# Pre-layernorm masked multi-head graph attention with a residual, over 128 graphs

A Trainium2 kernel in raw Bass, and a series of changes to it. Each change is traced through the code, then its result is given.

The kernel handles 128 samples of 128 rows by 384 features as a software pipeline over five engine programs, each made of unrolled first steps, a hardware loop of eight samples a trip and unrolled last steps. At step `s` each engine serves several samples at once, with statistics, normalisation, the transposes of `h_rows` and the Q, K and V projections running some samples ahead of the attention for sample `s`. Projection operands are split into a high and a low F32R part and multiplied in three passes, while Q and K are projected for groups of four samples. The Sync engine loads `x` and `adj` and stores the output, the Scalar queue loads weights and biases, and ring buffers in SBUF and shared PSUM banks pass data on. Semaphores that count finished samples, heads, tiles or transfers order producers, consumers and slot reuse.

## The reference

~~~python
import numpy as np
import jax
import jax.numpy as jnp
def _softmax(x, axis=-1):
    return jax.nn.softmax(x, axis=axis)
def _gelu(x):
    return jax.nn.gelu(x, approximate=True)
def _silu(x):
    return jax.nn.silu(x)
def _sigmoid(x):
    return jax.nn.sigmoid(x)
def _layernorm(x, axis=-1, eps=1e-05):
    m = jnp.mean(x, axis=axis, keepdims=True)
    v = jnp.var(x, axis=axis, keepdims=True)
    return (x - m) / jnp.sqrt(v + eps)
def _scatter_add(tgt, idx, src, axis=0):
    return tgt.at[idx].add(src)
def _segment_sum(src, seg, n):
    return jax.ops.segment_sum(src, seg, n)
kernel_name = 'mk_adj_preln_d1_adj_r2_c2107b'
def setup_inputs(seed: int=0):
    np.random.seed(seed)
    _w = jnp.asarray
    def _rec_inputs():
        import jax
        import jax.numpy as jnp
        _gk = jax.random.key(seed)
        x = -0.0001538 + 1 * jax.random.normal(jax.random.fold_in(_gk, 1), (128, 128, 384), jnp.float32)
        _a = jax.random.bernoulli(jax.random.fold_in(_gk, 2), 0.03125, (128, 128, 128))
        _a = jnp.logical_or(_a, jnp.eye(128, dtype=bool))
        adj = _a
        return (x, adj)
    x, adj = _rec_inputs()
    def _L0_gnn_setup():
        import jax, jax.numpy as jnp
        import numpy as np
        B, S, H = (4, 1024, 384)
        NUM_HEADS = 6
        HEAD_SIZE = H // NUM_HEADS
        NEG = -9000000000000000.0
        def _heads(x):
            b, s, _ = x.shape
            return x.reshape(b, s, NUM_HEADS, HEAD_SIZE).transpose(0, 2, 1, 3)
        key = jax.random.key(seed)
        ks = jax.random.split(key, 10)
        seq_inputs = jax.random.normal(ks[0], (B, S, H), dtype=jnp.float32)
        gm = jax.random.randint(ks[1], (B, S, S), 0, 2) > 0
        graph_mask = gm | jnp.eye(S, dtype=bool)[None]
        sc = 1.0 / np.sqrt(H)
        Wq = jax.random.normal(ks[2], (H, H), dtype=jnp.float32) * sc
        bq = jnp.zeros((H,), dtype=jnp.float32)
        Wk = jax.random.normal(ks[3], (H, H), dtype=jnp.float32) * sc
        bk = jnp.zeros((H,), dtype=jnp.float32)
        Wv = jax.random.normal(ks[4], (H, H), dtype=jnp.float32) * sc
        bv = jnp.zeros((H,), dtype=jnp.float32)
        Wf = jax.random.normal(ks[5], (H, H), dtype=jnp.float32) * sc
        bf = jnp.zeros((H,), dtype=jnp.float32)
        return {'seq_inputs': seq_inputs, 'Wq': Wq, 'bq': bq, 'Wk': Wk, 'bk': bk, 'Wv': Wv, 'bv': bv, 'Wf': Wf, 'bf': bf, 'graph_mask': graph_mask}
    _L0_gnn_all = _L0_gnn_setup()
    _L0_gnn_in = {k: v for k, v in _L0_gnn_all.items() if k in ('Wq', 'bq', 'Wk', 'bk', 'Wv', 'bv', 'Wf', 'bf')}
    del _L0_gnn_all
    return {'x': x, 'adj': adj, 'L0_gnn_Wq': _L0_gnn_in['Wq'], 'L0_gnn_bq': _L0_gnn_in['bq'], 'L0_gnn_Wk': _L0_gnn_in['Wk'], 'L0_gnn_bk': _L0_gnn_in['bk'], 'L0_gnn_Wv': _L0_gnn_in['Wv'], 'L0_gnn_bv': _L0_gnn_in['bv'], 'L0_gnn_Wf': _L0_gnn_in['Wf'], 'L0_gnn_bf': _L0_gnn_in['bf']}
def reference(x, adj, L0_gnn_Wq, L0_gnn_bq, L0_gnn_Wk, L0_gnn_bk, L0_gnn_Wv, L0_gnn_bv, L0_gnn_Wf, L0_gnn_bf):
    import jax
    import jax.numpy as jnp
    def _L0_gnn_ref(seq_inputs, Wq, bq, Wk, bk, Wv, bv, Wf, bf, graph_mask):
        import jax, jax.numpy as jnp
        import numpy as np
        B, S, H = (4, 1024, 384)
        NUM_HEADS = 6
        HEAD_SIZE = H // NUM_HEADS
        NEG = -9000000000000000.0
        def _heads(x):
            b, s, _ = x.shape
            return x.reshape(b, s, NUM_HEADS, HEAD_SIZE).transpose(0, 2, 1, 3)
        q = _heads(seq_inputs @ Wq + bq)
        k = _heads(seq_inputs @ Wk + bk)
        v = _heads(seq_inputs @ Wv + bv)
        scores = jnp.einsum('bhqd,bhkd->bhqk', q, k) / np.sqrt(HEAD_SIZE)
        bias = jnp.where(graph_mask, 0.0, NEG)[:, None]
        probs = jax.nn.softmax(scores + bias, axis=-1)
        ctx = jnp.einsum('bhqk,bhkd->bhqd', probs, v)
        ctx = ctx.transpose(0, 2, 1, 3).reshape(seq_inputs.shape[0], seq_inputs.shape[1], H)
        return ctx @ Wf + bf
    h = jnp.maximum(_layernorm(x, axis=-1), 0.0)
    x = x + _L0_gnn_ref(h, L0_gnn_Wq, L0_gnn_bq, L0_gnn_Wk, L0_gnn_bk, L0_gnn_Wv, L0_gnn_bv, L0_gnn_Wf, L0_gnn_bf, adj)
    return x
_drawn_inputs = setup_inputs
def setup_inputs(seed=0):
    import zlib
    import numpy as np
    out = dict(_drawn_inputs(seed))
    spreads = {'L0_gnn_bq': (0.0, 0.67),
     'L0_gnn_bk': (0.0, 0.8),
     'L0_gnn_bv': (0.0, 0.1),
     'L0_gnn_bf': (0.0, 0.1)}
    factors = {}
    for name, (base, spread) in spreads.items():
        noise = np.random.default_rng([zlib.crc32(name.encode()), seed]).standard_normal(out[name].shape)
        drawn = base * np.exp(spread * noise) if base else spread * noise
        out[name] = jnp.asarray(drawn.astype(out[name].dtype))
    for name, factor in factors.items():
        out[name] = (out[name] * factor).astype(out[name].dtype)
    return out
~~~

## The kernel

This version passes the check below.

~~~python
from contextlib import ExitStack
import concourse.bass as bass
from concourse import mybir
F32 = mybir.dt.float32
F32R = mybir.dt.float32r
U8 = mybir.dt.uint8
ALU = mybir.AluOpType
ACT = mybir.ActivationFunctionType
P = 128
RING = 8
GROUP = 4
LEAD_M = 10
LEAD_N = 9
LEAD_H = 8
LEAD_V = 4
LEAD_X = 4
NORM_EPS = 1e-5
MASKED = 9000000000000000.0
def bass_preln_graph_attention(nc, x, adj, Wq, bq, Wk, bk, Wv, bv, Wf, bf, out):
    B, S, H = x.shape
    C = H // P
    D = 64
    NH = H // D
    HALF = NH // 2
    ROOT = 0.125
    O_RING = 4
    N_RING = 4
    TILES = 2 * C
    SHARE = [[0], [1, 2], [3, 4], [5]]
    assert S == P and H == C * P and C == 3 and D * NH == H and B % RING == 0
    START, FIRST = -LEAD_M, GROUP
    LOOPS = (B - LEAD_M - FIRST) // RING
    SPLIT_W = START + 3
    AFTER, END = FIRST + RING * LOOPS, B + 1
    with ExitStack() as ctx:
        def sb(name, shape, dt=F32):
            return ctx.enter_context(nc.sbuf_tensor(name, shape, dt))
        def psum(name, shape):
            return ctx.enter_context(nc.psum_tensor(name, shape, F32))
        def sem(name):
            return ctx.enter_context(nc.semaphore(name))
        w_raw = sb("w_raw", [P, 4, C, H])
        w_hi = sb("w_hi", [P, 4, C, H], F32R)
        w_lo = sb("w_lo", [P, 4, C, H], F32R)
        bias_qk = sb("bias_qk", [P, TILES])
        bv_rows = sb("bv_rows", [P, H])
        bf_rows = sb("bf_rows", [P, H])
        ident = sb("ident", [P, P])
        minus_half = sb("minus_half", [P, 1])
        x_in = sb("x_in", [P, RING, H])
        x_bf = sb("x_bf", [P, RING, H])
        h_rows = sb("h_rows", [P, 2, H])
        hT_hi = sb("hT_hi", [P, C, RING, P], F32R)
        hT_lo = sb("hT_lo", [P, C, RING, P], F32R)
        qkT = sb("qkT", [P, TILES, 2, GROUP * P])
        v_rows = sb("v_rows", [P, RING, H])
        adj_in = sb("adj_in", [P, 2, GROUP, P], U8)
        mask = sb("mask", [P, 2, P])
        neg_scores = sb("neg_scores", [P, NH, P])
        neg_max = sb("neg_max", [P, NH])
        probs = sb("probs", [P, NH, P])
        row_sum = sb("row_sum", [P, NH])
        inv_sum = sb("inv_sum", [P, NH])
        probs_n = sb("probs_n", [P, NH, P])
        pT = sb("pT", [P, 2, NH, P])
        cT_hi = sb("cT_hi", [P, 2, C, P], F32R)
        cT_lo = sb("cT_lo", [P, 2, C, P], F32R)
        out_rows = sb("out_rows", [P, O_RING, H])
        bn = sb("bn", [P, N_RING, 6])
        mean_var = sb("mean_var", [P, N_RING, 2])
        var_eps = sb("var_eps", [P, N_RING, 1])
        rstd = sb("rstd", [P, N_RING, 1])
        shift = sb("shift", [P, N_RING, 1])
        ps_even = psum("ps_even", [P, 512])
        ps_odd = psum("ps_odd", [P, 512])
        ps_pT = psum("ps_pT", [P, 2, 512])
        ps_ctx = psum("ps_ctx", [P, 512])
        ps_hT = psum("ps_hT", [P, 512])
        ps_v = psum("ps_v", [P, 512])
        ps_qk = psum("ps_qk", [P, 512])
        w_loaded = [sem(f"w_loaded{i}") for i in range(4)]
        b_loaded = sem("b_loaded")
        x_loaded = [sem(f"x_loaded{i}") for i in range(RING)]
        adj_loaded = [sem(f"adj_loaded{i}") for i in range(2)]
        out_stored = [sem(f"out_stored{i}") for i in range(O_RING)]
        zeroed = sem("zeroed")
        consts_ready = sem("consts_ready")
        w_hi_ready = sem("w_hi_ready")
        w_lo_ready = sem("w_lo_ready")
        bn_done = sem("bn_done")
        moments = sem("moments")
        var_ready = sem("var_ready")
        rstd_done = sem("rstd_done")
        norm_ready = sem("norm_ready")
        h_ready = sem("h_ready")
        hT_ready = sem("hT_ready")
        hT_hi_ready = sem("hT_hi_ready")
        hT_split = sem("hT_split")
        qk_ready = sem("qk_ready")
        qk_drained = sem("qk_drained")
        v_ready = sem("v_ready")
        v_drained = sem("v_drained")
        x_bf_ready = sem("x_bf_ready")
        mask_ready = sem("mask_ready")
        scores_ready = sem("scores_ready")
        masked = sem("masked")
        exp_done = sem("exp_done")
        inv_ready = sem("inv_ready")
        probs_ready = sem("probs_ready")
        pT_ready = sem("pT_ready")
        pT_drained = sem("pT_drained")
        ctx_ready = sem("ctx_ready")
        cT_hi_ready = sem("cT_hi_ready")
        cT_split = sem("cT_split")
        proj_ready = sem("proj_ready")
        out_ready = sem("out_ready")
        pool_passed, dve_passed = sem("pool_passed"), sem("dve_passed")
        adj_rows = adj
        W_V, W_Q, W_K, W_F = range(4)
        w_dram = [w.rearrange("(c p) n -> p c n", p=P) for w in (Wv, Wq, Wk, Wf)]
        def count(it, s, per=1, plus=0):
            return it * (RING * per) + (s * per + plus)
        def lap(it, s, ring=RING):
            return it * (RING // ring) + (s // ring + 1)
        def wait(eng, semaphore, value):
            if not isinstance(value, int) or value > 0:
                eng.wait_ge(semaphore, value)
        def held(eng, value):
            return value if isinstance(value, int) else eng.snap(value)
        def inside(it, s):
            return not isinstance(it, int) or 0 <= s < B
        def run(eng, step):
            for s in range(START, FIRST):
                step(0, s)
            with eng.Fori(0, LOOPS) as it:
                for s in range(FIRST, FIRST + RING):
                    step(it, s)
            for s in range(AFTER, END):
                step(0, s)
        def group_tiles(it, s):
            g = s // GROUP + 1
            if isinstance(it, int) and not 0 <= g < B // GROUP:
                return []
            return [(t, it * (2 * TILES) + (g * TILES + t)) for t in SHARE[s % GROUP]]
        def out_bank(s):
            return (ps_v, ps_qk)[len(SHARE[s % GROUP]) - 1]
        def tiles_before(it, s, place):
            s -= 1
            while len(SHARE[s % GROUP]) <= place:
                s -= 1
            g = s // GROUP + 1
            return it * (2 * TILES) + (g * TILES + SHARE[s % GROUP][place] + 1)
        block = ctx.enter_context(nc.Block())
        @block.sync
        def _(sp):
            LEAD = 13
            LEAD_ADJ = 2 * GROUP
            def at(it, s):
                return held(sp, count(it, s))
            def load_x(it, s):
                if inside(it, s):
                    here = at(it, s)
                    wait(sp, x_bf_ready, count(it, s, plus=1 - RING))
                    wait(sp, h_ready, count(it, s, plus=1 - RING))
                    sp.dma_start(x_in[:, s % RING, :], x[bass.ds(here, 1), :, :].rearrange("b p n -> (b p) n")).then_inc(x_loaded[s % RING], 16)
            def load_adj(it, s):
                if inside(it, s) and s % GROUP == 0:
                    here, made = at(it, s), held(sp, count(it, s, plus=-GROUP))
                    if not isinstance(it, int):
                        sp.wait_ge(adj_loaded[s // GROUP % 2], 16)
                    wait(sp, mask_ready, made)
                    sp.dma_start(adj_in[:, s // GROUP % 2, :, :], adj_rows[:, bass.ds(here, GROUP), :]).then_inc(adj_loaded[s // GROUP % 2], 16)
            def store(it, s):
                here = at(it, s)
                wait(sp, out_ready, count(it, s, plus=1))
                sp.dma_start(out[bass.ds(here, 1), :, :].rearrange("b p n -> (b p) n"), out_rows[:, s % O_RING, :]).then_inc(out_stored[s % O_RING], 16)
            for s in range(LEAD):
                load_x(0, s)
                if s < LEAD_ADJ:
                    load_adj(0, s)
            loops = (B - LEAD) // RING
            with sp.Fori(0, loops) as it:
                for s in range(RING):
                    store(it, s)
                    load_x(it, s + LEAD)
                    load_adj(it, s + LEAD_ADJ)
            for s in range(RING * loops, B):
                store(0, s)
                load_x(0, s + LEAD)
                load_adj(0, s + LEAD_ADJ)
            for i in range(O_RING):
                sp.wait_ge(out_stored[i], 16 * (B // O_RING))
        @block.gpsimd
        def _(pool):
            pool.memset(ident[:], 0.0).then_inc(zeroed, 1)
            pool.memset(minus_half[:], -0.5).then_inc(consts_ready, 1)
            pool.wait_ge(zeroed, 1)
            pool.affine_select(out=ident[:], in_=ident[:], compare_op=ALU.not_equal, fill=1.0, base=0,
                               pattern=[[-1, P]], channel_multiplier=1).then_inc(consts_ready, 1)
            pool.wait_ge(consts_ready, 2)
            def norm_factors(it, s):
                if not inside(it, s):
                    return
                r = s % N_RING
                wait(pool, h_ready, count(it, s, plus=1 - N_RING))
                wait(pool, var_ready, count(it, s, plus=1))
                pool.tensor_tensor(rstd[:, r, :], var_eps[:, r, :], minus_half[:], ALU.pow).then_inc(rstd_done, 1)
                wait(pool, rstd_done, count(it, s, plus=1))
                pool.sem_inc(pool_passed)
                pool.tensor_scalar(shift[:, r, :], mean_var[:, r, 0:1], rstd[:, r, :], -1.0, ALU.mult, ALU.mult).then_inc(norm_ready, 1)
            def make_mask(it, s):
                if not inside(it, s):
                    return
                wait(pool, masked, count(it, s - 2, NH, NH))
                wait(pool, adj_loaded[s // GROUP % 2], lap(it, s) * 16)
                pool.sem_inc(pool_passed)
                pool.tensor_scalar(mask[:, s % 2, :], adj_in[:, s // GROUP % 2, s % GROUP, :], -1.0,
                                   MASKED / ROOT, ALU.add, ALU.mult).then_inc(mask_ready, 1)
            def add_bf(it, s):
                if not inside(it, s):
                    return
                if isinstance(it, int) and s == 0:
                    pool.wait_ge(b_loaded, 64)
                wait(pool, out_ready, count(it, s, plus=1 - RING))
                wait(pool, x_loaded[s % RING], lap(it, s) * 16)
                pool.tensor_tensor(x_bf[:, s % RING, :], x_in[:, s % RING, :], bf_rows[:], ALU.add).then_inc(x_bf_ready, 1)
            def normalise(it, s):
                if not inside(it, s):
                    return
                wait(pool, pT_ready, count(it, s))
                wait(pool, inv_ready, count(it, s, plus=1))
                pool.sem_inc(pool_passed)
                for h in range(NH):
                    last = pool.tensor_scalar(probs_n[:, h, :], probs[:, h, :], inv_sum[:, h:h + 1], 1.0,
                                              ALU.mult, ALU.mult)
                last.then_inc(probs_ready, 1)
            def step(it, s):
                make_mask(it, s + 1)
                add_bf(it, s + LEAD_X)
                normalise(it, s)
                norm_factors(it, s + LEAD_M)
            run(pool, step)
        @block.scalar
        def _(act):
            act.dma_start(w_raw[:, W_V, :, :], w_dram[W_V]).then_inc(w_loaded[W_V], 16)
            act.dma_start(w_raw[:, W_Q, :, :], w_dram[W_Q]).then_inc(w_loaded[W_Q], 16)
            with nc.allow_non_contiguous_dma("biases, a column for each chunk of features"):
                act.dma_start(bias_qk[:, 0:C], bq.rearrange("(c p) -> p c", p=P)).then_inc(b_loaded, 16)
                act.dma_start(bias_qk[:, C:TILES], bk.rearrange("(c p) -> p c", p=P)).then_inc(b_loaded, 16)
            act.dma_start(bv_rows[:], bv.rearrange("(a n) -> a n", a=1).broadcast_to([P, H])).then_inc(b_loaded, 16)
            act.dma_start(bf_rows[:], bf.rearrange("(a n) -> a n", a=1).broadcast_to([P, H])).then_inc(b_loaded, 16)
            act.dma_start(w_raw[:, W_K, :, :], w_dram[W_K]).then_inc(w_loaded[W_K], 16)
            act.dma_start(w_raw[:, W_F, :, :], w_dram[W_F]).then_inc(w_loaded[W_F], 16)
            def layer_norm(it, s):
                if not inside(it, s):
                    return
                wait(act, hT_ready, count(it, s, plus=-1))
                wait(act, x_loaded[s % RING], lap(it, s) * 16)
                wait(act, norm_ready, count(it, s, plus=1))
                act.activation(h_rows[:, s % 2, :], x_in[:, s % RING, :], ACT.Relu,
                               bias=shift[:, s % N_RING, :], scale=rstd[:, s % N_RING, :]).then_inc(h_ready, 1)
            def exps(it, s):
                if not inside(it, s):
                    return
                wait(act, probs_ready, count(it, s))
                for h in range(NH):
                    wait(act, masked, count(it, s, NH, h + 1))
                    last = act.activation(probs[:, h, :], neg_scores[:, h, :], ACT.Exp,
                                          bias=neg_max[:, h:h + 1], scale=-1.0, accum_out=row_sum[:, h:h + 1])
                last.then_inc(exp_done, 1)
            def hT_to_hi(it, s):
                if not inside(it, s):
                    return
                wait(act, hT_ready, count(it, s, plus=1))
                act.activation(hT_hi[:, :, s % RING, :], ps_hT[:, 0:H].rearrange("p (c n) -> p c n", c=C),
                               ACT.Copy).then_inc(hT_hi_ready, 1)
            def drain_qk(it, s):
                for place, (t, number) in enumerate(group_tiles(it, s)):
                    if isinstance(it, int) and number == 0:
                        act.wait_ge(b_loaded, 64)
                    wait(act, qk_ready, number + 1)
                    act.activation(qkT[:, t, (s // GROUP + 1) % 2, :], (ps_qk, ps_v)[place][:, :], ACT.Identity,
                                   bias=bias_qk[:, t:t + 1]).then_inc(qk_drained, 1)
            def drain_pT(it, s):
                if not inside(it, s):
                    return
                wait(act, pT_ready, count(it, s, plus=1))
                act.activation(pT[:, s % 2, :, :].rearrange("p (b h) n -> p b (h n)", b=2), ps_pT[:, :, 0:HALF * P],
                               ACT.Copy).then_inc(pT_drained, 1)
            def step(it, s):
                exps(it, s)
                layer_norm(it, s + LEAD_N)
                drain_qk(it, s)
                hT_to_hi(it, s + LEAD_H)
                drain_pT(it, s)
                if isinstance(it, int) and s - SPLIT_W in range(4):
                    i = s - SPLIT_W
                    act.wait_ge(w_loaded[i], 16)
                    act.activation(w_hi[:, i, :, :], w_raw[:, i, :, :], ACT.Copy).then_inc(w_hi_ready, 1)
            run(act, step)
        @block.tensor
        def _(pe):
            pe.wait_ge(consts_ready, 2)
            def three_passes(o, hi, lo, w_hi_part, w_lo_part, stationary_w=False):
                n = 0
                for c in range(C):
                    for a, w in ((hi, w_hi_part), (hi, w_lo_part), (lo, w_hi_part)):
                        lhsT, rhs = (w(c), a(c)) if stationary_w else (a(c), w(c))
                        last = pe.matmul(o, lhsT, rhs, start=(n == 0), stop=(n == 3 * C - 1))
                        n += 1
                return last
            def scores(it, s):
                if not inside(it, s):
                    return
                g = s // GROUP
                if s % GROUP == 0:
                    wait(pe, qk_drained, it * (2 * TILES) + (g + 1) * TILES)
                wait(pe, masked, count(it, s, NH))
                j = (s % GROUP) * P
                for h in range(NH):
                    rows = slice(D * (h % 2), D * (h % 2) + D)
                    bank = (ps_even, ps_odd)[h % 2]
                    last = pe.matmul(bank[:, (h // 2) * P:(h // 2 + 1) * P],
                                     qkT[rows, h // 2, g % 2, j:j + P], qkT[rows, C + h // 2, g % 2, j:j + P],
                                     start=True, stop=True)
                last.then_inc(scores_ready, 1)
            def context(it, s):
                if not inside(it, s):
                    return
                wait(pe, v_drained, count(it, s, plus=1))
                wait(pe, cT_split, count(it, s))
                wait(pe, pT_drained, count(it, s, plus=1))
                for h in range(NH):
                    o = D * (h % 2)
                    last = pe.matmul(ps_ctx[o:o + D, (h // 2) * P:(h // 2 + 1) * P],
                                     v_rows[:, s % RING, h * D:(h + 1) * D], pT[:, s % 2, h, :],
                                     start=True, stop=True)
                last.then_inc(ctx_ready, 1)
            def transpose_h(it, s):
                if not inside(it, s):
                    return
                wait(pe, hT_split, count(it, s))
                wait(pe, h_ready, count(it, s, plus=1))
                for c in range(C):
                    last = pe.transpose(ps_hT[:, c * P:(c + 1) * P], h_rows[:, s % 2, c * P:(c + 1) * P], ident[:])
                last.then_inc(hT_ready, 1)
            def project_v(it, s):
                if not inside(it, s):
                    return
                step_s = s - LEAD_V
                if isinstance(it, int) and s == 0:
                    pe.wait_ge(w_lo_ready, W_V + 1)
                wait(pe, v_drained, count(it, s))
                wait(pe, out_ready, count(it, step_s - 1))
                wait(pe, qk_drained, tiles_before(it, step_s, 1))
                wait(pe, hT_split, count(it, s, plus=1))
                r = s % RING
                three_passes(ps_v[:, 0:H], lambda c: hT_hi[:, c, r, :], lambda c: hT_lo[:, c, r, :],
                             lambda c: w_hi[:, W_V, c, :], lambda c: w_lo[:, W_V, c, :]).then_inc(v_ready, 1)
            def project_qk(it, s):
                g = s // GROUP + 1
                slots = slice(g % 2 * GROUP, g % 2 * GROUP + GROUP)
                for place, (t, number) in enumerate(group_tiles(it, s)):
                    if t == 0:
                        wait(pe, hT_split, count(it, g * GROUP, plus=GROUP))
                    if place:
                        wait(pe, v_drained, count(it, s + LEAD_V, plus=1))
                    else:
                        wait(pe, qk_drained, tiles_before(it, s, 0))
                    i, m = (W_Q, W_K)[t // C], t % C
                    if isinstance(it, int) and g == 0:
                        pe.wait_ge(w_lo_ready, i + 1)
                    cols = slice(m * P, (m + 1) * P)
                    three_passes(ps_qk[:, :] if place == 0 else ps_v[:, :],
                                 lambda c: hT_hi[:, c, slots, :], lambda c: hT_lo[:, c, slots, :],
                                 lambda c: w_hi[:, i, c, cols], lambda c: w_lo[:, i, c, cols],
                                 stationary_w=True).then_inc(qk_ready, 1)
            def project_out(it, s):
                if not inside(it, s):
                    return
                if isinstance(it, int) and s == 0:
                    pe.wait_ge(w_lo_ready, W_F + 1)
                tiles = group_tiles(it, s + 1)
                if len(tiles) == 2:
                    wait(pe, qk_drained, tiles[0][1] + 1)
                elif inside(it, s + 1 + LEAD_V):
                    wait(pe, v_drained, count(it, s + 1 + LEAD_V, plus=1))
                wait(pe, out_ready, count(it, s))
                wait(pe, cT_split, count(it, s, plus=1))
                r = s % 2
                three_passes(out_bank(s + 1)[:, 0:H], lambda c: cT_hi[:, r, c, :], lambda c: cT_lo[:, r, c, :],
                             lambda c: w_hi[:, W_F, c, :], lambda c: w_lo[:, W_F, c, :]).then_inc(proj_ready, 1)
            def transpose_probs(it, s):
                if not inside(it, s):
                    return
                wait(pe, pT_drained, count(it, s))
                wait(pe, probs_ready, count(it, s, plus=1))
                for h in range(NH):
                    c = (h % HALF) * P
                    last = pe.transpose(ps_pT[:, h // HALF, c:c + P], probs_n[:, h, :], ident[:])
                last.then_inc(pT_ready, 1)
            def step(it, s):
                scores(it, s)
                context(it, s - 1)
                project_v(it, s + LEAD_V)
                project_qk(it, s)
                project_out(it, s - 1)
                transpose_h(it, s + LEAD_H)
                transpose_probs(it, s)
            run(pe, step)
        @block.vector
        def _(dve):
            def row_moments(it, s):
                if not inside(it, s):
                    return
                r = s % N_RING
                wait(dve, norm_ready, count(it, s, plus=1 - N_RING))
                wait(dve, x_loaded[s % RING], lap(it, s) * 16)
                dve.bn_stats(bn[:, r, :], x_in[:, s % RING, :]).then_inc(bn_done, 1)
                wait(dve, bn_done, count(it, s, plus=1))
                dve.sem_inc(dve_passed)
                dve.bn_aggr(mean_var[:, r, :], bn[:, r, :]).then_inc(moments, 1)
                wait(dve, moments, count(it, s, plus=1))
                dve.tensor_scalar(var_eps[:, r, :], mean_var[:, r, 1:2], NORM_EPS, None, ALU.add).then_inc(var_ready, 1)
            def mask_and_max(it, s):
                if not inside(it, s):
                    return
                wait(dve, mask_ready, count(it, s, plus=1))
                wait(dve, scores_ready, count(it, s, plus=1))
                dve.sem_inc(dve_passed)
                for h in range(NH):
                    bank = (ps_even, ps_odd)[h % 2]
                    dve.tensor_tensor_reduce(neg_scores[:, h, :], bank[:, (h // 2) * P:(h // 2 + 1) * P],
                                             mask[:, s % 2, :], -ROOT, 3.0e38, ALU.add, ALU.min,
                                             neg_max[:, h:h + 1]).then_inc(masked, 1)
            def split_context(it, s):
                if not inside(it, s):
                    return
                r = s % 2
                wait(dve, ctx_ready, count(it, s, plus=1))
                dve.tensor_copy(cT_hi[:, r, :, :].rearrange("p c n -> p (c n)"), ps_ctx[:, 0:H]).then_inc(cT_hi_ready, 1)
                wait(dve, cT_hi_ready, count(it, s, plus=1))
                dve.tensor_tensor(cT_lo[:, r, :, :].rearrange("p c n -> p (c n)"), ps_ctx[:, 0:H],
                                  cT_hi[:, r, :, :].bitcast(F32).rearrange("p c n -> p (c n)"),
                                  ALU.subtract).then_inc(cT_split, 1)
            def invert_sums(it, s):
                if not inside(it, s):
                    return
                wait(dve, exp_done, count(it, s, plus=1))
                dve.reciprocal(inv_sum[:], row_sum[:]).then_inc(inv_ready, 1)
            def hT_to_lo(it, s):
                if not inside(it, s):
                    return
                wait(dve, hT_hi_ready, count(it, s, plus=1))
                dve.tensor_tensor(hT_lo[:, :, s % RING, :], ps_hT[:, 0:H].rearrange("p (c n) -> p c n", c=C),
                                  hT_hi[:, :, s % RING, :].bitcast(F32), ALU.subtract).then_inc(hT_split, 1)
            def drain_v(it, s):
                if not inside(it, s):
                    return
                if isinstance(it, int) and s == 0:
                    dve.wait_ge(b_loaded, 64)
                wait(dve, v_ready, count(it, s, plus=1))
                dve.tensor_tensor(v_rows[:, s % RING, :], ps_v[:, 0:H], bv_rows[:], ALU.add).then_inc(v_drained, 1)
            def residual(it, s):
                if not inside(it, s):
                    return
                wait(dve, x_bf_ready, count(it, s, plus=1))
                wait(dve, out_stored[s % O_RING], (lap(it, s, O_RING) - 1) * 16)
                wait(dve, proj_ready, count(it, s, plus=1))
                dve.tensor_tensor(out_rows[:, s % O_RING, :], out_bank(s + 1)[:, 0:H], x_bf[:, s % RING, :],
                                  ALU.add).then_inc(out_ready, 1)
            def step(it, s):
                mask_and_max(it, s)
                split_context(it, s - 1)
                drain_v(it, s + LEAD_V)
                invert_sums(it, s)
                residual(it, s - 1)
                row_moments(it, s + LEAD_M)
                hT_to_lo(it, s + LEAD_H)
                if isinstance(it, int) and s - SPLIT_W in range(4):
                    i = s - SPLIT_W
                    dve.wait_ge(w_hi_ready, i + 1)
                    dve.tensor_tensor(w_lo[:, i, :, :], w_raw[:, i, :, :], w_hi[:, i, :, :].bitcast(F32),
                                      ALU.subtract).then_inc(w_lo_ready, 1)
            run(dve, step)
_INS = ["x", "adj", "L0_gnn_Wq", "L0_gnn_bq", "L0_gnn_Wk", "L0_gnn_bk", "L0_gnn_Wv", "L0_gnn_bv", "L0_gnn_Wf", "L0_gnn_bf"]
def kernel(**inputs):
    import numpy as _np
    import concourse.bacc as _bacc
    from concourse import mybir as _mybir
    from concourse.bass_utils import run_bass_kernel_spmd as _run
    nc = _bacc.Bacc("TRN2", target_bir_lowering=False, num_devices=1)
    arrays, args = {}, []
    for name in _INS:
        a = _np.asarray(inputs[name])
        if name == "adj":
            a = a.transpose(1, 0, 2)
        a = _np.ascontiguousarray(a)
        arrays[f"in_{name}_dram"] = a
        args.append(nc.dram_tensor(f"in_{name}_dram", a.shape, _mybir.dt.from_np(a.dtype), kind="ExternalInput").ap())
    shape = inputs["x"].shape
    args.append(nc.dram_tensor("out_0_dram", shape, _mybir.dt.from_np(_np.dtype("float32")), kind="ExternalOutput").ap())
    bass_preln_graph_attention(nc, *args)
    r = _run(nc, [arrays], core_ids=[0])
    return r.results[0]["out_0_dram"]
~~~

## The check

Each version is built for the chip and then run in the instruction-level simulator with its race detector on. The run must end, and the outputs must be finite and agree with the reference within bounds. A version can fail by a data race (a PSUM bank conflict among them), a semaphore race, a deadlock, NaN or inf, wrong values, a read of memory that it has not written, or a refusal by the build. The simulator fills memory that was never written with NaN and refuses most reads of bytes that still belong to an earlier tile.

## Change 1, to the kernel above

~~~diff
--- before.py
+++ after.py
@@ -235,15 +235,15 @@
                                               ALU.mult, ALU.mult)
                 last.then_inc(probs_ready, 1)
             def step(it, s):
+                norm_factors(it, s + LEAD_H)
                 make_mask(it, s + 1)
                 add_bf(it, s + LEAD_X)
                 normalise(it, s)
-                norm_factors(it, s + LEAD_M)
             run(pool, step)
         @block.scalar
         def _(act):
-            act.dma_start(w_raw[:, W_V, :, :], w_dram[W_V]).then_inc(w_loaded[W_V], 16)
-            act.dma_start(w_raw[:, W_Q, :, :], w_dram[W_Q]).then_inc(w_loaded[W_Q], 16)
+            act.dma_start(w_raw[:, 0, :, :], w_dram[0]).then_inc(w_loaded[0], 16)
+            act.dma_start(w_raw[:, 1, :, :], w_dram[1]).then_inc(w_loaded[1], 16)
             with nc.allow_non_contiguous_dma("biases, a column for each chunk of features"):
                 act.dma_start(bias_qk[:, 0:C], bq.rearrange("(c p) -> p c", p=P)).then_inc(b_loaded, 16)
                 act.dma_start(bias_qk[:, C:TILES], bk.rearrange("(c p) -> p c", p=P)).then_inc(b_loaded, 16)
~~~

The change moves `norm_factors` from the end of the Pool step, for sample `s + LEAD_M`, to its front, for sample `s + LEAD_H`, and writes two weight indices as literals. Two things are to be checked: whether `layer_norm` for sample `s + LEAD_N` can always get its `norm_ready` count without a cycle of waits, and whether `row_moments` leaves `mean_var` and `var_eps` slots intact until `norm_factors` has read them.

In ACT's step `s`, `layer_norm(it, s + LEAD_N)` needs `norm_ready` at `s + 10`, raised by `norm_factors` for sample `s + 9`, now the first call of Pool step `s + 1`. Pool must first finish step `s`, where `normalise(it, s)` waits for `pT_ready` at `s`, a product of PE step `s - 1`, and for `inv_ready` at `s + 1`. `invert_sums(it, s)` supplies the latter after `exp_done`, and `exps(it, s)` stands ahead of `layer_norm` in ACT's step. What PE and DVE do before that needs ACT only through step `s - 1`. `var_ready` at `s + 10` comes from DVE step `s - 1`. No wait leads back to the parked ACT instruction.

`row_moments` for sample n waits for `norm_ready` at n - 3, so `norm_factors` for n - 4, the previous owner of slot n % 4, is complete. That increment sits on the `shift` instruction, which reads `mean_var` and follows the `rstd_done` wait covering the read of `var_eps`. At n = `s + 10` it needs only Pool step `s - 2`. The literals 0 and 1 equal `W_V` and `W_Q`.

Verdict: it passes the check.

Result: the version passed the check.

## Change 2, to the kernel above

~~~diff
--- before.py
+++ after.py
@@ -187,7 +187,7 @@
             for s in range(RING * loops, B):
                 store(0, s)
                 load_x(0, s + LEAD)
-                load_adj(0, s + LEAD_ADJ)
+                load_adj(0, s + LEAD - GROUP)
             for i in range(O_RING):
                 sp.wait_ge(out_stored[i], 16 * (B // O_RING))
         @block.gpsimd
~~~

The change makes the `load_adj` calls after the Sync engine's loop take sample `s + LEAD - GROUP` in place of `s + LEAD_ADJ`. Two things are to be checked: whether every group of `adj` is loaded exactly once across the hand-over from the loop to the tail, and whether each count that `make_mask` awaits on `adj_loaded` is reached.

The Sync loop has `loops = (B - LEAD) // RING` = 115 // 8 = 14 trips, and before it the groups at samples 0 and 4 are loaded. Inside it `s + LEAD_ADJ` adds 8, so the last trip issues samples 112 and 116 and its final call looks at sample 119. The tail begins at position 112 and now adds 13 - 4 = 9, so it looks at 121, 122, 123 and 124. Only multiples of 4 below 128 issue, so 124 is loaded and sample 120, group 30, is named by no call.

Group 30 belongs to slot 0. `adj_loaded[0]` receives groups 0, 2, ..., 28, which is 15 × 16 = 240. `make_mask` for sample 120 waits for `lap(it, s) * 16` = 16 × 16 = 256, and no load that adds to it remains.

Pool parks there in step 119, ahead of `normalise` for sample 119, so `probs_ready` stays 119. `transpose_probs` needs 120, ACT's `drain_pT` needs `pT_ready` at 120, DVE needs `mask_ready` at 121 and `store` needs `out_ready` at 120. The kernel deadlocks.

Verdict: it deadlocks.

Result: the version deadlocked.

~~~text
DeadlockException: Deadlock detected!
simulate(): machine quiescent with 18 timeline(s) still parked — deadlock:
  The program has branches, so an instruction said to be still to come may never run.
  Core 0: PL is stuck at I-763 (EventSemaphore, just before kernel.py:217): adj_loaded0 (Sem113) is 240 and must be >= 256. Everything found on this core that adds to it has run; SP I-111 (DMACopy, kernel.py:172) is the last in program order.
  Core 0: ACT is stuck at I-1525 (Activation, kernel.py:288): pT_ready (Sem143) is 119 and must be >= 120. PE I-2988 (Matmult, kernel.py:400) would add 1, but comes 5 instructions after I-2983, where PE is stuck; 8 more instructions would add to it.
  Core 0: PE is stuck at I-2983 (
~~~

## Change 3, to the kernel above

~~~diff
--- before.py
+++ after.py
@@ -9,7 +9,6 @@
 P = 128
 RING = 8
 GROUP = 4
-LEAD_M = 10
 LEAD_N = 9
 LEAD_H = 8
 LEAD_V = 4
@@ -24,13 +23,12 @@
     HALF = NH // 2
     ROOT = 0.125
     O_RING = 4
-    N_RING = 4
     TILES = 2 * C
     SHARE = [[0], [1, 2], [3, 4], [5]]
     assert S == P and H == C * P and C == 3 and D * NH == H and B % RING == 0
-    START, FIRST = -LEAD_M, GROUP
-    LOOPS = (B - LEAD_M - FIRST) // RING
-    SPLIT_W = START + 3
+    START, FIRST = -LEAD_N, GROUP
+    LOOPS = (B - LEAD_N - FIRST) // RING
+    SPLIT_W = START + 2
     AFTER, END = FIRST + RING * LOOPS, B + 1
     with ExitStack() as ctx:
         def sb(name, shape, dt=F32):
@@ -66,11 +64,11 @@
         cT_hi = sb("cT_hi", [P, 2, C, P], F32R)
         cT_lo = sb("cT_lo", [P, 2, C, P], F32R)
         out_rows = sb("out_rows", [P, O_RING, H])
-        bn = sb("bn", [P, N_RING, 6])
-        mean_var = sb("mean_var", [P, N_RING, 2])
-        var_eps = sb("var_eps", [P, N_RING, 1])
-        rstd = sb("rstd", [P, N_RING, 1])
-        shift = sb("shift", [P, N_RING, 1])
+        bn = sb("bn", [P, 2, 6])
+        mean_var = sb("mean_var", [P, 2, 2])
+        var_eps = sb("var_eps", [P, 2, 1])
+        rstd = sb("rstd", [P, 2, 1])
+        shift = sb("shift", [P, 2, 1])
         ps_even = psum("ps_even", [P, 512])
         ps_odd = psum("ps_odd", [P, 512])
         ps_pT = psum("ps_pT", [P, 2, 512])
@@ -153,8 +151,7 @@
         block = ctx.enter_context(nc.Block())
         @block.sync
         def _(sp):
-            LEAD = 13
-            LEAD_ADJ = 2 * GROUP
+            LEAD = 12
             def at(it, s):
                 return held(sp, count(it, s))
             def load_x(it, s):
@@ -176,18 +173,18 @@
                 sp.dma_start(out[bass.ds(here, 1), :, :].rearrange("b p n -> (b p) n"), out_rows[:, s % O_RING, :]).then_inc(out_stored[s % O_RING], 16)
             for s in range(LEAD):
                 load_x(0, s)
-                if s < LEAD_ADJ:
+                if s < LEAD - GROUP:
                     load_adj(0, s)
             loops = (B - LEAD) // RING
             with sp.Fori(0, loops) as it:
                 for s in range(RING):
                     store(it, s)
                     load_x(it, s + LEAD)
-                    load_adj(it, s + LEAD_ADJ)
+                    load_adj(it, s + LEAD - GROUP)
             for s in range(RING * loops, B):
                 store(0, s)
                 load_x(0, s + LEAD)
-                load_adj(0, s + LEAD_ADJ)
+                load_adj(0, s + LEAD - GROUP)
             for i in range(O_RING):
                 sp.wait_ge(out_stored[i], 16 * (B // O_RING))
         @block.gpsimd
@@ -197,12 +194,13 @@
             pool.wait_ge(zeroed, 1)
             pool.affine_select(out=ident[:], in_=ident[:], compare_op=ALU.not_equal, fill=1.0, base=0,
                                pattern=[[-1, P]], channel_multiplier=1).then_inc(consts_ready, 1)
+            pool.wait_ge(b_loaded, 64)
             pool.wait_ge(consts_ready, 2)
             def norm_factors(it, s):
                 if not inside(it, s):
                     return
-                r = s % N_RING
-                wait(pool, h_ready, count(it, s, plus=1 - N_RING))
+                r = s % 2
+                wait(pool, h_ready, count(it, s, plus=-1))
                 wait(pool, var_ready, count(it, s, plus=1))
                 pool.tensor_tensor(rstd[:, r, :], var_eps[:, r, :], minus_half[:], ALU.pow).then_inc(rstd_done, 1)
                 wait(pool, rstd_done, count(it, s, plus=1))
@@ -219,8 +217,6 @@
             def add_bf(it, s):
                 if not inside(it, s):
                     return
-                if isinstance(it, int) and s == 0:
-                    pool.wait_ge(b_loaded, 64)
                 wait(pool, out_ready, count(it, s, plus=1 - RING))
                 wait(pool, x_loaded[s % RING], lap(it, s) * 16)
                 pool.tensor_tensor(x_bf[:, s % RING, :], x_in[:, s % RING, :], bf_rows[:], ALU.add).then_inc(x_bf_ready, 1)
@@ -235,10 +231,10 @@
                                               ALU.mult, ALU.mult)
                 last.then_inc(probs_ready, 1)
             def step(it, s):
+                norm_factors(it, s + LEAD_N)
                 make_mask(it, s + 1)
                 add_bf(it, s + LEAD_X)
                 normalise(it, s)
-                norm_factors(it, s + LEAD_M)
             run(pool, step)
         @block.scalar
         def _(act):
@@ -258,7 +254,7 @@
                 wait(act, x_loaded[s % RING], lap(it, s) * 16)
                 wait(act, norm_ready, count(it, s, plus=1))
                 act.activation(h_rows[:, s % 2, :], x_in[:, s % RING, :], ACT.Relu,
-                               bias=shift[:, s % N_RING, :], scale=rstd[:, s % N_RING, :]).then_inc(h_ready, 1)
+                               bias=shift[:, s % 2, :], scale=rstd[:, s % 2, :]).then_inc(h_ready, 1)
             def exps(it, s):
                 if not inside(it, s):
                     return
@@ -413,8 +409,8 @@
             def row_moments(it, s):
                 if not inside(it, s):
                     return
-                r = s % N_RING
-                wait(dve, norm_ready, count(it, s, plus=1 - N_RING))
+                r = s % 2
+                wait(dve, norm_ready, count(it, s, plus=-1))
                 wait(dve, x_loaded[s % RING], lap(it, s) * 16)
                 dve.bn_stats(bn[:, r, :], x_in[:, s % RING, :]).then_inc(bn_done, 1)
                 wait(dve, bn_done, count(it, s, plus=1))
@@ -470,12 +466,12 @@
                 dve.tensor_tensor(out_rows[:, s % O_RING, :], out_bank(s + 1)[:, 0:H], x_bf[:, s % RING, :],
                                   ALU.add).then_inc(out_ready, 1)
             def step(it, s):
+                row_moments(it, s + LEAD_N)
                 mask_and_max(it, s)
                 split_context(it, s - 1)
                 drain_v(it, s + LEAD_V)
                 invert_sums(it, s)
                 residual(it, s - 1)
-                row_moments(it, s + LEAD_M)
                 hT_to_lo(it, s + LEAD_H)
                 if isinstance(it, int) and s - SPLIT_W in range(4):
                     i = s - SPLIT_W
~~~

The change drops `LEAD_M` and `N_RING`, runs `row_moments` and `norm_factors` first in their steps at `LEAD_N`, halves the statistics rings, loads `x` twelve samples ahead and moves Pool's `b_loaded` wait. Two things are to be checked: whether no slot of `var_eps`, `rstd` or `shift` is rewritten before its last reader finishes, and whether the waits of the reordered steps and loads form no cycle.

Sample n uses statistics slot n % 2, last used by n - 2. `norm_factors` waits for `h_ready` at n - 1, so `layer_norm` for n - 2 has finished reading `rstd` and `shift`. `row_moments` waits for `norm_ready` at n - 1; that increment is on the `shift` instruction of n - 2, which reads `mean_var` and follows the `rstd_done` wait for the read of `var_eps`. `bn` is covered by DVE's own `moments` wait. No slot is rewritten early.

At step `s`, `row_moments(it, s + LEAD_N)` needs `norm_ready` at `s + 8`, from Pool step `s - 2`, and the load of sample `s + 9`, which follows `store` of `s - 3`, a product of DVE step `s - 2`. Pool's first call then needs that result and `layer_norm` of ACT step `s - 2`; ACT's `layer_norm` needs that Pool call. Among these three calls the order within a step is DVE, Pool, ACT, and their other waits reach back to earlier steps; the remaining calls keep the order that the kernel above gave them. Pool's `b_loaded` wait ends because ACT issues the four bias DMAs without waiting.

Verdict: it passes the check.

Result: the version passed the check.

## Change 4, on top of change 3

~~~diff
--- before.py
+++ after.py
@@ -194,7 +194,6 @@
             pool.wait_ge(zeroed, 1)
             pool.affine_select(out=ident[:], in_=ident[:], compare_op=ALU.not_equal, fill=1.0, base=0,
                                pattern=[[-1, P]], channel_multiplier=1).then_inc(consts_ready, 1)
-            pool.wait_ge(b_loaded, 64)
             pool.wait_ge(consts_ready, 2)
             def norm_factors(it, s):
                 if not inside(it, s):
@@ -217,6 +216,8 @@
             def add_bf(it, s):
                 if not inside(it, s):
                     return
+                if isinstance(it, int) and s == 0:
+                    pool.wait_ge(b_loaded, 64)
                 wait(pool, out_ready, count(it, s, plus=1 - RING))
                 wait(pool, x_loaded[s % RING], lap(it, s) * 16)
                 pool.tensor_tensor(x_bf[:, s % RING, :], x_in[:, s % RING, :], bf_rows[:], ALU.add).then_inc(x_bf_ready, 1)
@@ -375,7 +376,7 @@
                 if not inside(it, s):
                     return
                 if isinstance(it, int) and s == 0:
-                    pe.wait_ge(w_lo_ready, W_F + 1)
+                    pe.wait_ge(w_lo_ready, 4)
                 tiles = group_tiles(it, s + 1)
                 if len(tiles) == 2:
                     wait(pe, qk_drained, tiles[0][1] + 1)
@@ -385,7 +386,7 @@
                 wait(pe, cT_split, count(it, s, plus=1))
                 r = s % 2
                 three_passes(out_bank(s + 1)[:, 0:H], lambda c: cT_hi[:, r, c, :], lambda c: cT_lo[:, r, c, :],
-                             lambda c: w_hi[:, W_F, c, :], lambda c: w_lo[:, W_F, c, :]).then_inc(proj_ready, 1)
+                             lambda c: w_hi[:, 3, c, :], lambda c: w_lo[:, 3, c, :]).then_inc(proj_ready, 1)
             def transpose_probs(it, s):
                 if not inside(it, s):
                     return
~~~

The change moves Pool's wait on `b_loaded` from its start into `add_bf` at sample 0, and writes `W_F` as a literal in `project_out`. Two things are to be checked: whether Pool passes the `b_loaded` wait before its first read of `bf_rows`, and whether the literals in `project_out` name the same weight slot and the same `w_lo_ready` count as `W_F` did.

`bf_rows` is read on Pool only by the `tensor_tensor` in `add_bf`. `step` calls `add_bf(it, s + LEAD_X)`, and `inside` drops samples below 0, so the first one served is sample 0, at Pool step -4. That step is in the unrolled range -9 to 3, where `it` is the integer 0, so the guard holds and `pool.wait_ge(b_loaded, 64)` is emitted just ahead of that read. Later samples follow it on the same queue. Four bias DMAs add 16 each, so 64 is reached only when all have landed, `bf_rows` included; ACT issues them before any wait.

`W_V, W_Q, W_K, W_F = range(4)` makes `W_F` 3, so `W_F + 1` is 4 and the slot in `w_hi` and `w_lo` is 3. DVE raises `w_lo_ready` once for each i from 0 to 3, each after `w_hi_ready` at i + 1. The count 4 therefore covers both halves of slot 3, and `project_out` for sample 0, at PE step 1, waits for it before its first matmul.

Verdict: it passes the check.

Result: the version passed the check.

## Change 5, on top of change 3

~~~diff
--- before.py
+++ after.py
@@ -194,7 +194,6 @@
             pool.wait_ge(zeroed, 1)
             pool.affine_select(out=ident[:], in_=ident[:], compare_op=ALU.not_equal, fill=1.0, base=0,
                                pattern=[[-1, P]], channel_multiplier=1).then_inc(consts_ready, 1)
-            pool.wait_ge(b_loaded, 64)
             pool.wait_ge(consts_ready, 2)
             def norm_factors(it, s):
                 if not inside(it, s):
@@ -217,6 +216,8 @@
             def add_bf(it, s):
                 if not inside(it, s):
                     return
+                if isinstance(it, int) and s == 0:
+                    pool.wait_ge(b_loaded, 64)
                 wait(pool, out_ready, count(it, s, plus=1 - RING))
                 wait(pool, x_loaded[s % RING], lap(it, s) * 16)
                 pool.tensor_tensor(x_bf[:, s % RING, :], x_in[:, s % RING, :], bf_rows[:], ALU.add).then_inc(x_bf_ready, 1)
~~~

The change moves Pool's wait on `b_loaded` from before its first step into `add_bf`, where it is emitted only for sample 0 outside the loop. Two things are to be checked: whether that guarded wait is emitted ahead of every Pool read of `bf_rows`, and whether the Pool work that now precedes it reads nothing that the bias DMAs write.

`run` calls `step` with the integer `it` = 0 for `s` from -9 to 3, then in the loop, then with 0 again from 116. `add_bf` receives `s + LEAD_X`, returns for negative samples, and meets sample 0 at step -4. There `isinstance(it, int) and s == 0` is true, so the wait stands ahead of the first `tensor_tensor` that reads `bf_rows`. Every later `add_bf` comes behind it on Pool's queue, and no other Pool call reads that buffer. The total of 64 is four DMAs at 16 each, so it cannot be reached with the `bf_rows` transfer unfinished.

Ahead of the wait Pool now runs `norm_factors` for samples 0 to 5, one at the front of each step from -9 to -4. These read `var_eps`, `minus_half`, `mean_var` and `rstd`, ordered by `consts_ready`, `var_ready` and `rstd_done`. `make_mask(it, s + 1)` and `normalise(it, s)` return, since their samples are still negative. The bias DMAs write only `bias_qk`, `bv_rows` and `bf_rows`, so none of this work touches them.

Verdict: it passes the check.

Result: the version passed the check.

## Change 6, on top of change 5

~~~diff
--- before.py
+++ after.py
@@ -246,8 +246,9 @@
                 act.dma_start(bias_qk[:, C:TILES], bk.rearrange("(c p) -> p c", p=P)).then_inc(b_loaded, 16)
             act.dma_start(bv_rows[:], bv.rearrange("(a n) -> a n", a=1).broadcast_to([P, H])).then_inc(b_loaded, 16)
             act.dma_start(bf_rows[:], bf.rearrange("(a n) -> a n", a=1).broadcast_to([P, H])).then_inc(b_loaded, 16)
-            act.dma_start(w_raw[:, W_K, :, :], w_dram[W_K]).then_inc(w_loaded[W_K], 16)
-            act.dma_start(w_raw[:, W_F, :, :], w_dram[W_F]).then_inc(w_loaded[W_F], 16)
+            act.dma_start(w_raw[:, 2, :, :], w_dram[2]).then_inc(w_loaded[2], 16)
+            act.dma_start(w_raw[:, 3, :, :], w_dram[3]).then_inc(w_loaded[3], 16)
+            act.wait_ge(b_loaded, 64)
             def layer_norm(it, s):
                 if not inside(it, s):
                     return
@@ -273,8 +274,6 @@
                                ACT.Copy).then_inc(hT_hi_ready, 1)
             def drain_qk(it, s):
                 for place, (t, number) in enumerate(group_tiles(it, s)):
-                    if isinstance(it, int) and number == 0:
-                        act.wait_ge(b_loaded, 64)
                     wait(act, qk_ready, number + 1)
                     act.activation(qkT[:, t, (s // GROUP + 1) % 2, :], (ps_qk, ps_v)[place][:, :], ACT.Identity,
                                    bias=bias_qk[:, t:t + 1]).then_inc(qk_drained, 1)
~~~

The change moves the Scalar engine's wait on `b_loaded` from `drain_qk` to just after its DMA issues, and writes `W_K` and `W_F` as literals there. Two things are to be checked: whether all four bias DMAs are issued before that wait, so it can end and cover every read of `bias_qk`, and whether the literal indices keep each weight paired with its `w_loaded` semaphore.

ACT's queue issues two weight loads, then the two halves of `bias_qk`, `bv_rows` and `bf_rows`, then two more weight loads, and only then meets `act.wait_ge(b_loaded, 64)`. None of these issues waits on a semaphore, so nothing the parked ACT owes can hold back the transfers. Each of the four bias DMAs adds 16. The Trainium skill's DMA page says that only a DMA's full 16 means its data has landed, and 64 is the full sum of all four. `bias_qk` is read only by the `ACT.Identity` activation in `drain_qk`, which follows the wait on the same engine. `add_bf` on Pool and `drain_v` on DVE keep their own `b_loaded` waits.

`W_V, W_Q, W_K, W_F = range(4)` gives `W_K` the value 2 and `W_F` the value 3. So `w_dram[2]` is still `Wk`, going to slot 2 of `w_raw` with `w_loaded[2]`, and `w_dram[3]` is `Wf` with slot 3 and `w_loaded[3]`. The split reads `w_raw[:, i, :, :]` after `act.wait_ge(w_loaded[i], 16)`, the same pairing.

Verdict: it passes the check.

Result: the version passed the check.

## Change 7, to the kernel above

~~~diff
--- before.py
+++ after.py
@@ -183,7 +183,7 @@
                 for s in range(RING):
                     store(it, s)
                     load_x(it, s + LEAD)
-                    load_adj(it, s + LEAD_ADJ)
+                    load_adj(it, s + LEAD - GROUP)
             for s in range(RING * loops, B):
                 store(0, s)
                 load_x(0, s + LEAD)
~~~

The change makes `load_adj` inside the Sync engine's loop take sample `s + LEAD - GROUP` in place of `s + LEAD_ADJ`, leaving the calls before and after the loop alone. Two things are to be checked: whether prologue, loop and tail together load every group of `adj` exactly once, and whether the `mask_ready` waits in `load_adj` and the `adj_loaded` waits in `make_mask` can all be met.

Before its loop the Sync engine loads the groups at samples 0 and 4. Inside, `s + LEAD - GROUP` is `s + 9`, a multiple of 4 only at `s` = 3 and `s` = 7, so trip `it` loads `8*it + 12` and `8*it + 16`. The first trip gives 12 and 16, and sample 8 is never loaded. A second fault is that 120 is loaded by the last trip and again by the tail at position 112, but the missing group is met first.

Sample 8 uses slot 0. `make_mask` for it, first in Pool step 7, waits for `adj_loaded[0]` at 2 × 16 = 32; only group 0 has arrived, giving 16. The next load into slot 0 is sample 16, at Sync position 7. Position 6 comes earlier, and its `load_x` of sample 19 waits for `x_bf_ready` at 19 + 1 - 8 = 12. The twelfth increment is `add_bf` for sample 11, which stands in Pool step 7 behind that `make_mask`, so the count is 11. Pool waits for Sync and Sync for Pool: a deadlock.

Verdict: it deadlocks.

Result: the version deadlocked.

~~~text
DeadlockException: Deadlock detected!
simulate(): machine quiescent with 18 timeline(s) still parked — deadlock:
  Core 0: PL waits for SP, SP waits for PL.
  The program has branches, so an instruction said to be still to come may never run.
  Core 0: PL is stuck at I-567 (EventSemaphore, just before kernel.py:217): adj_loaded0 (Sem113) is 16 and must be >= 32. SP I-237 (DMACopy, kernel.py:172) would add 16, but comes 10 instructions after I-210, where SP is stuck; 1 more instruction would add to it.
  Core 0: SP is stuck at I-210 (EventSemaphore, just before kernel.py:165): x_bf_ready (Sem136) is 11 and must be >= 12. PL I-475 (TensorTensor, kernel.py:226
~~~
